# A change to a kernel

A Trainium2 kernel in raw Bass. Each change is traced through the code before it is run; then its result is given, and at the end why.

## The inputs

The reference program's inputs, by name, type and shape:

~~~text
L0_attn_x: float32 [2, 1024, 256]
L0_attn_W_K: float32 [16, 128, 256]
L0_attn_W_Q: float32 [16, 128, 256]
L0_attn_W_V: float32 [16, 128, 256]
L0_attn_W_O: float32 [256, 2048]
L0_ffn_router_weight: float32 [32, 256]
L0_ffn_e_score_correction_bias: float32 [32]
L0_ffn_gate_proj: float32 [32, 128, 256]
L0_ffn_up_proj: float32 [32, 128, 256]
L0_ffn_down_proj: float32 [32, 256, 128]
L0_ffn_shared_gate: float32 [256, 256]
L0_ffn_shared_up: float32 [256, 256]
L0_ffn_shared_down: float32 [256, 256]
~~~

## The kernel

This version passes the check below. Parts that the changes do not touch are left out, as marked.

~~~python
import concourse.bass as bass
import numpy as np
from concourse import mybir
from contextlib import ExitStack
F32 = mybir.dt.float32
F32R = mybir.dt.float32r
BF16 = mybir.dt.bfloat16
ALU = mybir.AluOpType
ACT = mybir.ActivationFunctionType
AX = mybir.AxisListType
P = 128
B, S, D = 2, 1024, 256
H, DH = 16, 128
E, I, SI = 32, 128, 256
G, TOPG, TOPK = 8, 4, 8
# ... lines 16 to 19 left out
ND = D // P
NT = S // P
NQ = 512
NC = S // NQ
BC = NQ // P
PAIRS = H // 2
EX = E + SI // I
PAIR = """
# ... lines 28 to 33 left out
START = """
# ... lines 35 to 37 left out
MIDDLE = """
# ... lines 39 to 44 left out
ROUTE = """
# ... lines 46 to 49 left out
V3.2 T3.5 X8 V3.3 T3.6 V3.4 T3.7 X9 R3.2 V3.5 V3.6 V3.7 X10 R3.3 W3.0 W3.1 X11
"""
LAST = """
# ... lines 53 to 75 stand in the diff
X_OWN = 4
ROWS = 2 * NT
TRS = 2 * (BC + NT)
BANKED = TRS + 2 * 2 * NC
NP = B * PAIRS
# ... lines 81 to 86 stand in the diff
GU = 2 * ND * I
# ... lines 88 to 99 stand in the diff
        if group:
            count[group] += 1
def count_of(order, what):
    return next(m for *item, m in walk(order) if tuple(item) == what)
# ... lines 104 to 110 stand in the diff
                              (PAIRS + 1, PAIRS + 2, SLOTS), (PAIRS + 2, PAIRS + 3, DISPATCH),
                              (PAIRS + 3, NP - 1, PAIR),
                              (NP - 1, NP, LAST)]:
# ... lines 114 to 116 left out
RUNS = runs()
X_ROUTE, X_SLOTS, X_LAST = RUNS[2][3], RUNS[3][3], RUNS[-1][3]
def each_pair(engine, pair, unroll_from=NP):
    for first, end, order, x_before in RUNS:
        b = first // PAIRS
        if end - first == 1 or first >= unroll_from:
            for p in range(first, end):
                pair(b, p, order, (p - first) * NX + x_before)
        else:
            with engine.Fori(first, end) as p:
# ... lines 127 to 145 stand in the diff
    return P * (r + 1)
def layer(nc, x, w_a, w_b, w_o, router, bias, experts, out):
    with ExitStack() as ctx:
        build(nc, ctx, x, w_a, w_b, w_o, router, bias, experts, out)
def build(nc, ctx, x, w_a, w_b, w_o, router, bias, experts, out):
    def sb(name, shape, dt=F32, until=ctx):
        return until.enter_context(nc.sbuf_tensor(name, shape, dt))
    def sem(name):
        return ctx.enter_context(nc.semaphore("s_" + name))
    ws = nc.dram_tensor("ws", [EX, P, WC], F32, kind="Internal").ap()
    xs = [nc.dram_tensor(f"xs_{b}", [TILES * P, D], F32, kind="Internal").ap() for b in range(B)]
    ys = [nc.dram_tensor(f"ys_{b}", [TILES * P, D], F32, kind="Internal").ap() for b in range(B)]
    acc = sb("acc", [P, B * NT, D])
    xT_hi = sb("xT_hi", [P, ND, B * S], F32R)
    xT_lo = sb("xT_lo", [P, ND, B * S], F32R)
    ident, ident_bf = sb("ident", [P, P]), sb("ident_bf", [P, P], BF16)
# ... lines 162 to 167 left out
    raw_a, a_hi, a_lo = sb("raw_a", [P, 1024]), sb("a_hi", [P, 1024], F32R), sb("a_lo", [P, 1024], F32R)
    raw_b, b_hi, b_lo = sb("raw_b", [P, 512]), sb("b_hi", [P, 512], F32R), sb("b_lo", [P, 512], F32R)
# ... lines 170 to 182 left out
    best, taken = sb("best", [P, NT, 8]), sb("taken", [P, NT, E])
    total, inv_total = sb("total", [P, NT]), sb("inv_total", [P, NT])
    coeff = sb("coeff", [P, NT, E])
    below, thr = sb("below", [P, E, E], BF16), sb("thr", [P, NT])
    tri, ones = sb("tri", [P, P], BF16), sb("ones", [P, P], BF16)
    chosen, seen = sb("chosen", [P, NT, E], BF16), sb("seen", [P, NT + 1, E], BF16)
    slots = [sb(f"slots{b}", [P, NT, TOPK], mybir.dt.int32) for b in range(B)]
    ck = [sb(f"ck{b}", [P, NT, TOPK]) for b in range(B)]
# ... lines 191 to 199 stand in the diff
        prob = [sb(f"prob{c}", [P, BC, NQ * (c + 1)], F32, attention) for c in range(NC)]
        pT_hi = [sb(f"pT_hi{n}", [P, NQ], F32R, attention) for n in range(3)]
        pT_lo = [sb(f"pT_lo{n}", [P, NQ], F32R, attention) for n in range(3)]
# ... lines 203 to 209 left out
    with ExitStack() as routing:
        room_b0 = [sb(f"room{n}", [P, S], F32, routing) for n in range(3)]
        counts_b0 = sb("counts", [P, (NT + 1) * E], F32, routing)
# ... lines 213 to 226 stand in the diff
    expT, counts = [expT_b0[:, :], expT_b1], [counts_b0[:, :], counts_b1]
    thr_int = slots[0][:, 0, 0:NT]
    ps_s = [ctx.enter_context(nc.psum_tensor(f"ps_s{n}", [P, S], F32)) for n in range(2)]
    ps_t = [ctx.enter_context(nc.psum_tensor(f"ps_t{n}", [P, NQ], F32)) for n in range(2)]
    ps_z = ctx.enter_context(nc.psum_tensor("ps_z", [P, NQ], F32))
    ps_x = ctx.enter_context(nc.psum_tensor("ps_x", [P, NQ], F32))
# ... lines 233 to 235 left out
    ps_y = [ps_t[1][:, :], ps_z[:, :]]
    s_const, s_load = sem("const"), [sem(f"load{n}") for n in range(B * NT // 2)]
# ... lines 238 to 246 left out
    s_pv = sem("pv")
    s_x, s_x_hi, s_x_free = sem("x"), sem("x_hi"), sem("x_free")
    s_z_hi, s_z_lo = sem("z_hi"), sem("z_lo")
    s_inv = sem("inv_sum")
    s_route, s_seen, s_slots, s_tables = sem("route"), sem("seen"), sem("slots"), sem("tables")
    s_zeroed, s_xs = sem("zeroed"), [sem(f"xs{b}") for b in range(B)]
    s_raw, s_pre = [sem(f"raw{n}") for n in range(2)], sem("pre_split")
    s_ws = [sem(f"ws{n}") for n in range(2)]
    s_ring, s_w = [sem(f"ring{n}") for n in range(RING)], sem("weights")
    s_xq, s_xT, s_xs_hi, s_xs_lo = [sem(f"xq{n}") for n in range(2)], sem("xT"), sem("xs_hi"), sem("xs_lo")
# ... lines 257 to 275 stand in the diff
        for n in range(B * NT // 2):
            b, t = divmod(2 * n, NT)
            sp.dma_start(acc[:, 2 * n:2 * n + 2, :],
                         x[b, t * P:(t + 2) * P, :].rearrange("(t p) d -> p t d", p=P))\
                .then_inc(s_load[n], 16)
        sp.dma_start(rw[:, :, :], router).then_inc(s_in, 16)
        sp.dma_start(bias_bc[:, :], bias.partition_broadcast(P)).then_inc(s_in, 16)
        for n in range(2):
            sp.dma_start(raw[n][:, :], experts[n]).then_inc(s_raw[n], 16)
            sp.sem_inc(s_ws[n], WS0)
# ... lines 286 to 291 left out
        def pair(p, now, then, count):
# ... lines 293 to 297 left out
            sp.wait_ge(s_o[1], p + O0)
            sp.dma_start(raw_o[:, 1, :], w_o[now * 2 + 1]).then_inc(s_raw_o[1], 16)
            for k in range(1, 3) if count else ():
                store_split(p * PRE + k, p, k, False)
            sp.wait_ge(s_b, p + 1)
            if then is not None:
                sp.dma_start(raw_b[:, :], w_b[then]).then_inc(s_raw_b, 16)
            sp.wait_ge(s_o[0], p + 1)
            if then is not None:
                sp.dma_start(raw_o[:, 0, :], w_o[then * 2]).then_inc(s_raw_o[0], 16)
# ... lines 308 to 315 stand in the diff
            pair(i, i, i + 1, PRE)
        pair(PAIRS - 1, PAIRS - 1, 0, PRE + 2)
# ... lines 318 to 356 stand in the diff
        pool.memset(neg_half[:, :], -0.5).then_inc(s_const, 1)
        pool.memset(zero[:, :], 0.0).then_inc(s_const, 1)
        pool.memset(ident_bf[:, :], 0.0).then_inc(s_const, 1)
        pool.memset(causal[:, :], 0.0).then_inc(s_const, 1)
        pool.wait_ge(s_const, 5)
        for m in (ident, ident_bf):
            pool.affine_select(out=m[:, :], in_=m[:, :], compare_op=ALU.not_equal, fill=1.0,
                               base=0, pattern=[[-1, P]], channel_multiplier=1).then_inc(s_const, 1)
        pool.affine_select(out=causal[:, :], in_=causal[:, :], compare_op=ALU.is_ge, fill=MASKED,
                           base=0, pattern=[[-1, P]], channel_multiplier=1).then_inc(s_const, 1)
# ... lines 367 to 376 left out
        def split_a(count):
            for part in range(2):
                at = slice(part * 512, (part + 1) * 512)
# ... lines 380 to 391 left out
        pool.memset(pL_hi[:, 0:P].bitcast(F32), 0.0).then_inc(s_const, 1)
        pool.memset(pL_lo[:, 0:P].bitcast(F32), 0.0).then_inc(s_const, 1)
        pool.memset(flat(taken), 0.0).then_inc(s_const, 1)
        pool.memset(ones[:, :], 1.0).then_inc(s_const, 1)
        pool.memset(seen[:, 0, :], 0.0).then_inc(s_const, 1)
# ... lines 397 to 405 stand in the diff
        pool.affine_select(out=tri[:, :], in_=tri[:, :], compare_op=ALU.is_gt, fill=0.0,
                           base=0, pattern=[[1, P]], channel_multiplier=-1).then_inc(s_const, 1)
        pool.affine_select(out=below[:, :, :], in_=below[:, :, :], compare_op=ALU.is_gt, fill=0.0,
                           base=0, pattern=[[1, E], [-1, E]], channel_multiplier=0).then_inc(s_const, 1)
        pool.affine_select(out=earlier[:, :, :], in_=earlier[:, :, :], compare_op=ALU.is_gt, fill=0.0,
                           base=0, pattern=[[1, G], [-1, G]], channel_multiplier=0).then_inc(s_const, 1)
        def split_v1(p, count, x_before):
            pool.wait_ge(s_x_free, x_before + X0)
# ... lines 414 to 428 left out
        def pair(b, p, order, x_before):
# ... lines 430 to 449 left out
                for k in range(1, 3):
                    pre_split(p, k, n)
                    n += 1
# ... lines 453 to 459 stand in the diff
                return
            pool.wait_ge(s_raw_b, 16 * p + 32)
            pool.wait_ge(s_x, x_before + count_of(order, ("X", X_OWN - 1, 0)) + 1)
# ... lines 463 to 470 left out
                    n += 1
        each_pair(pool, pair, PAIRS + 3)
        power(6)
# ... lines 474 to 493 stand in the diff
        pe.wait_ge(s_const, 8)
        def three(to, w_hi, w_lo, m_hi, m_lo, start, stop):
            pe.matmul(to, w_hi, m_hi, start=start, stop=False)
# ... lines 497 to 504 left out
        def project(b, n, bank, weights):
            a, what, part = PROJ[n]
# ... lines 507 to 520 left out
            else:
                at = 0 if what == "q" else ND * DH
# ... lines 523 to 528 left out
        def scores(a, r, row, x_need):
# ... lines 530 to 532 left out
            to = ps_s[r % 2]
# ... lines 534 to 542 left out
        def transpose(c, n, bank, use, rows):
            pe.wait_ge(s_bank_free, use + BANK0 - 1)
            pe.wait_ge(s_exp, rows + EXP0)
            for j in range(max(n - c * BC, 0), BC):
                last = pe.transpose(bank[:, j * P:(j + 1) * P], prob[c][:, j, n * P:(n + 1) * P],
                                    ident[:, :])
            last.then_inc(s_bank, 1)
# ... lines 550 to 585 left out
        def logits(b, c, to):
            at = slice(b * S + c * NQ, b * S + (c + 1) * NQ)
# ... lines 588 to 591 left out
        def transpose_scores(to, b):
# ... lines 593 to 595 left out
            last.then_inc(s_x, 1)
        def count_ranks(b):
            pe.wait_ge(s_seen, b + 1)
            pe.matmul(ps_x[:, 0:NT * E], ones[:, :], seen[:, 0:NT, :].rearrange("p t e -> p (t e)"),
                      start=True, stop=False)
# ... lines 601 to 607 stand in the diff
                pe.wait_ge(s_exp, NP * ROWS + EXP0 - 1 + g)
# ... lines 609 to 630 stand in the diff
                hi, lo = [weights[g][j][:, at:at + GU].rearrange("p (m d i) -> p d m i", m=2, d=ND)
                          for at in (0, WH)]
                to = ps_gu[g % 2][:, j * 2 * I:(j + 1) * 2 * I].rearrange("p (m i) -> p m i", m=2)
                for d in range(ND):
                    last = three(to, *rows[j][d], hi[:, d], lo[:, d], d == 0, d == ND - 1)
# ... lines 636 to 642 stand in the diff
            for j in range(2):
                for d in range(ND):
                    at = (j * ND + d) * P
# ... lines 646 to 648 left out
        def transpose_h(g):
            if g == 0:
                pe.wait_ge(s_bank_free, BANK0 + NP * BANKED)
            else:
                pe.wait_ge(s_hT_lo, g)
            pe.wait_ge(s_h, g + 1)
# ... lines 655 to 669 stand in the diff
                pe.wait_ge(s_z_lo, NP * 4)
            for j in range(2):
                at = slice(j * I, (j + 1) * I)
                w = weights[g][j]
                hi, lo = w[:, GU:WH], w[:, WH + GU:]
                to = ps_y[g % 2][:, 0:D] if what == "s" else ps_y[g % 2][:, j * D:(j + 1) * D]
# ... lines 676 to 691 left out
        for kind, k, n, m in walk(START):
# ... lines 693 to 697 left out
            elif kind == "X":
                half = 1 if PROJ[k][1] != "v" and PROJ[k][2] == 1 or k >= X_OWN + 6 else 0
                pe.wait_ge(s_x_free, X0 + count_of(START, ("Y", half, ND - 1)) + 1)
                project(0, k, bank, 1 if k < X_OWN + 4 else 2)
            elif kind == "R":
                scores(0, n, n, count_of(START, ("X", X_OWN + 1, 0)) + 1)
        pe.wait_ge(s_const, CONSTS)
        pe.wait_ge(s_router, 1)
# ... lines 706 to 712 stand in the diff
                    project(b if own else then, k, ps_x,
                            p + 1 if own else 2 * (p + 1) + (1 if k < X_OWN + 4 else 2))
                elif kind == "Y":
                    transpose_xn(norm_of(order, k), n, ps_x)
                elif kind == "L":
                    logits(k, n, ps_x)
                elif kind == "M":
# ... lines 720 to 725 stand in the diff
                    attend(kind, k, n, m, p, order, x_before)
        each_pair(pe, pair)
        for kind, g, _ in tail_items():
            moe(kind, g)
    @block.scalar
    def _(act):
        act.dma_start(raw_a[:, :], w_a[0]).then_inc(s_raw_a, 16)
        act.dma_start(raw_b[:, :], w_b[0]).then_inc(s_raw_b, 16)
# ... lines 734 to 739 left out
        def project(n, bank, use):
            a, what, part = PROJ[n]
# ... lines 742 to 759 left out
        def attend(kind, k, n, m, p):
# ... lines 761 to 765 left out
            elif kind == "T":
# ... lines 767 to 770 left out
                to = pL_hi[:, P:] if j == BC - 1 else pT_hi[t % 3][:, j * P:]
                act.activation(to, ps_t[m % 2][:, j * P:], ACT.Copy).then_inc(s_hi, 1)
            elif kind == "V" and n == (c + 1) * BC - 1:
                act.wait_ge(s_pv, p * TRS + m + PV0 + 1)
                act.activation(z_hi[:, :], ps_z[:, :], ACT.Copy).then_inc(s_z_hi, 1)
        def load_rows(q):
            b, i = divmod(q, PT // 2)
            if i == 0:
                act.wait_ge(s_xs[b], 16 * NT * TOPK)
            act.dma_start(xq[q % 2], xs[b][i * NQ:(i + 1) * NQ, :].rearrange("(t p) d -> p t d", p=P))\
                .then_inc(s_xq[q % 2], 16)
        def store_rows(q):
# ... lines 783 to 798 stand in the diff
                act.wait_ge(s_hT, g + 1)
# ... lines 800 to 812 stand in the diff
                act.wait_ge(s_gu, g - 1)
                act.activation(xs_hi[g % 2], ps_xT[u % 2], ACT.Copy).then_inc(s_xs_hi, 1)
                if u % 2 and u // 2 + 2 < B * PT // 2:
                    load_rows(u // 2 + 2)
        for kind, k, n, m in walk(START):
# ... lines 818 to 824 left out
        def pair(_, p, order, x_before):
            for kind, k, n, m in walk(order):
# ... lines 827 to 830 left out
                elif kind == "L":
                    act.wait_ge(s_x, x_before + m + 1)
                    act.activation(expT[k][:, n * NQ:(n + 1) * NQ], ps_x[0:E, :], ACT.Exp,
                                   scale=-1.0).then_inc(s_x_hi, 1)
                elif kind == "M":
                    act.wait_ge(s_x, x_before + m + 1)
                    act.activation(flat(score), ps_x[:, 0:NT * E], ACT.Copy).then_inc(s_x_hi, 1)
# ... lines 838 to 843 stand in the diff
                    attend(kind, k, n, m, p)
        each_pair(act, pair)
# ... lines 846 to 852 stand in the diff
        dve.sem_inc(s_x_free, X0)
        def norm(q, stage):
            k, tile = q % 2, q % (B * NC) * BC
            if stage < 2 and q < B * NC:
                dve.wait_ge(s_load[2 * q + stage], 16)
            if stage < 2:
                own = q * STATS
                for t in range(2 * stage, 2 * stage + 2):
                    dve.bn_stats(stats[:, k, t, :], acc[:, tile + t, :]).then_inc(s_stats, 1)
# ... lines 862 to 887 left out
        def xn_low(half, d, bank, use):
            at = slice(half * NQ, (half + 1) * NQ)
# ... lines 890 to 892 left out
        def project(n, bank, use):
            a, what, part = PROJ[n]
# ... lines 895 to 913 left out
        def attend(kind, k, n, m, b, p):
# ... lines 915 to 933 left out
            elif kind == "W":
                dve.wait_ge(s_bank, p * BANKED + m + 1)
                dve.wait_ge(s_inv, p * 4 + k + 1)
                for j in range(2):
                    q = 2 * n + j
                    to = acc[:, b * NT + c * BC + q, :]
# ... lines 940 to 944 left out
        def step(*instructions):
            nonlocal routed
            for instruction in instructions:
                instruction.then_inc(s_route, 1)
            routed += len(instructions)
        def ready():
            dve.wait_ge(s_route, routed)
        m4 = biased[:, :, :].rearrange("p t (g k) -> p t g k", k=E // G)
        def route(b, stage):
# ... lines 954 to 967 left out
            elif stage == 2:
                step(dve.tensor_tensor(group[:, :, :], group[:, :, :], pair_a[:, :, :], ALU.max))
                ready()
                step(dve.tensor_tensor(group[:, :, :], group[:, :, :], pair_b[:, :, :], ALU.max))
            elif stage == 3:
# ... lines 973 to 979 stand in the diff
                step(dve.tensor_tensor(above, other, this, ALU.is_gt),
                     dve.tensor_tensor(level, other, this, ALU.is_equal))
# ... lines 982 to 1017 left out
        def dispatch(b, stage):
# ... lines 1019 to 1022 left out
            wide = [r.rearrange("p (a e) -> p a e", e=E) for r in room]
            if stage == 0:
                for t in range(NT):
                    ready()
                    add = dve.tensor_tensor(seen[:, t + 1, :], seen[:, t, :], chosen[:, t, :], ALU.add)
                    if t < NT - 1:
                        step(add)
                add.then_inc(s_seen, 1)
            elif stage == 1:
                over = room[0][:, 0:E * NT].rearrange("p (e j) -> p e j", j=NT)
# ... lines 1033 to 1039 stand in the diff
                ready()
                step(dve.tensor_tensor(end[:, :], base[:, :], tiles[:, :], ALU.add))
            elif stage == 4:
# ... lines 1043 to 1067 left out
            else:
                third = (stage - 13) // 2
                j = slice(third * E, (third + 1) * E)
                done = room[third % 2][0:1, :].rearrange("p (j e) -> p j e", e=E)
# ... lines 1072 to 1074 left out
                else:
                    step(dve.reduce_sum(owner[0:1, j], done, AX.X))
                if stage == 18:
# ... lines 1078 to 1089 stand in the diff
                    dve.wait_ge(s_hT, g - 1)
                by = [t.rearrange("p (j i) -> p j i", j=2) for t in (h[g % 2], sg[g % 2])]
                dve.tensor_tensor(by[0], by[1],
                                  ps_gu[g % 2].rearrange("p (j m i) -> p j m i", j=2, m=2)[:, :, 1],
                                  ALU.mult).then_inc(s_h, 1)
            elif kind == "B":
                dve.wait_ge(s_hT_hi, g + 1)
                dve.tensor_tensor(hT_lo[g % 2], ps_hT, hT_hi[g % 2].bitcast(F32),
                                  ALU.subtract).then_inc(s_hT_lo, 1)
# ... lines 1099 to 1105 stand in the diff
                dve.wait_ge(s_xs_hi, u + 1)
                dve.tensor_tensor(xs_lo[g % 2], ps_xT[u % 2], xs_hi[g % 2].bitcast(F32),
# ... lines 1108 to 1121 stand in the diff
            if kind == "N":
                norm(k, n)
            elif kind == "Y":
# ... lines 1125 to 1131 left out
        def pair(b, p, order, x_before):
            for kind, k, n, m in walk(order):
# ... lines 1134 to 1148 left out
                elif kind == "M":
                    dve.wait_ge(s_x_hi, x_before + m + 1)
                    dve.reciprocal(flat(score), flat(score)).then_inc(s_x_free, 1)
# ... lines 1152 to 1155 left out
                elif kind == "Q":
                    dve.wait_ge(s_x_hi, x_before + m + 1)
                    dve.tensor_tensor(rooms[k][0][:, 0:E * NT].rearrange("p (e j) -> p e j", j=NT),
# ... lines 1159 to 1164 stand in the diff
                    attend(kind, k, n, m, b, p)
        each_pair(dve, pair)
        for kind, k, n in tail_items():
# ... lines 1168 to 1171 left out
def kernel(**inputs):
# ... lines 1173 to 1180 left out
    first = [w[0::2].reshape(PAIRS, P, ND * DH) for w in (wq, wk)]
    second = [w[1::2].reshape(PAIRS, P, ND * DH) for w in (wq, wk)]
# ... lines 1183 to 1190 left out
    arrays = {
# ... lines 1192 to 1197 left out
        "experts": np.concatenate([gate.reshape(EX, P, ND * I), up.reshape(EX, P, ND * I), down],
                                  axis=2),
# ... lines 1200 to 1208 left out
~~~

## The check

Each version is built for the chip and then run in the instruction-level simulator with its race detector on. The run must end, and the outputs must be finite and agree with the reference within bounds. A version can fail by a data race, a semaphore race, a deadlock, NaN or inf, wrong values, a read of memory that it has not written, or a refusal by the build. The simulator fills memory that was never written with NaN and refuses most reads of bytes that still belong to an earlier tile.

## Change 1, to the kernel above

~~~diff
--- before.py
+++ after.py
@@ -53,23 +53,10 @@
 R0.0 T0.0 T0.1 X0 R0.1 R0.2 T0.2 V0.0 T0.3 X1 R0.3 R1.0 V0.1 X2 V0.2 V0.3 T1.0 T1.1 R1.1 R1.2 W0.0
 W0.1 V1.0 R1.3 T1.2 T1.3 X3 V1.1 T1.4 V1.2 T1.5 V1.3 T1.6 V1.4 T1.7 V1.5 T2.0 V1.6 V1.7 R2.0 R2.1
 W1.0 T2.1 R2.2 W1.1 V2.0 T2.2 R2.3 T2.3 V2.1 A0 V2.2 T3.0 V2.3 T3.1 A1 W2.0 W2.1 V3.0 T3.2 V3.1
-N2.0 T3.3 T3.4 N2.1 V3.2 T3.5 V3.3 T3.6 V3.4 T3.7 V3.5 N2.2 V3.6 V3.7 N2.3 Y2.0 W3.0 W3.1 N3.0
-Y2.1 N3.1 B0 N3.2 A2 N3.3 C0 B1 Y3.0 A3 Y3.1 C1 B2 L1.0 A4 L1.1 C2 M1 B3 G1.0 A5 G1.1 C3 G1.2 B4
-A6 G1.3 C4 G1.4 B5 A7 G1.5 C5 G1.6 B6 A8 G1.7 C6 G1.8 B7 A9 G1.9 C7 K1.0 B8 A10 Q1 K1.1 K1.2 K1.3
-C8 K1.4 K1.5 K1.6 B9 A11 C9 K1.7 K1.8 K1.9 B10 A12 K1.10 K1.11 K1.12 C10 K1.13 K1.14 B11 A13 K1.15
-K1.16 C11 B12 K1.17 K1.18
+N2.0 T3.3 T3.4 N2.1 V3.2 T3.5 V3.3 T3.6 V3.4 T3.7 V3.5 N2.2 V3.6 V3.7 N2.3 Y2.0 W3.0 W3.1
 """
 def items(order):
     return [(w[0], *(int(i) for i in w[1:].split(".")), *([0] * ("." not in w))) for w in order.split()]
-def woven(order, extra):
-    result = list(order)
-    for n, item in reversed(list(enumerate(extra))):
-        result.insert((n + 1) * len(order) // (len(extra) + 1), item)
-    return result
-START, PAIR, MIDDLE = items(START), items(PAIR), items(MIDDLE)
-ROUTE, LAST = items(ROUTE), items(LAST)
-SLOTS = woven(PAIR, [("G", 0, n) for n in range(10)] + [("K", 0, 0), ("Q", 0, 0)])
-DISPATCH = woven(PAIR, [("K", 0, n) for n in range(1, 19)])
 PROJ = [(1, "q", 0), (1, "k", 0), (1, "q", 1), (1, "k", 1),
         (0, "q", 0), (0, "k", 0), (0, "q", 1), (0, "k", 1)] + [(None, "v", n) for n in range(NT // 2)]
 NX = len(PROJ)
@@ -81,6 +68,7 @@
 STATS, APPLY = 2 * BC + 1, BC + 4
 TILES = 96
 PT = TILES // 2
+WORD = 16
 BIG = 16384.0
 RING, WC = 8, 6 * D
 WH = WC // 2
@@ -88,12 +76,58 @@
 PRE = 4
 NS = B * NT
 NTASK = NS + B * PT
-TAIL = 12
-COMBINE = NS + PT + 12
+TASKS = [("s", 0, NT), ("m", 0, PT), ("m", 1, PT), ("s", 1, NT)]
+TAIL = 36
+COMBINE = NT + PT + 12
+BY_POOL = NT * TOPK // 2
+YQ, GATHERS = 4, 16
+def task(g):
+    for what, b, n in TASKS:
+        if g < n:
+            return what, b, g
+        g -= n
+def is_rows(g):
+    return NT <= g < NT + B * PT
+def step_items(n):
+    result = [("A", n + 2, 0)] * (n + 2 < NTASK) + [("C", n, 0)]
+    return result + [("E", n + 4, 0)] * is_rows(n + 4) + [("B", n + 1, 0)] * (n + 1 < NTASK)
+def after_attention():
+    extra = items("N3.0 Y2.1 N3.1 N3.2 N3.3 Y3.0 Y3.1 L1.0 L1.1 M1")
+    extra += [("G", 1, n) for n in range(10)] + [("K", 1, 0), ("Q", 1, 0)]
+    extra += [("K", 1, n) for n in range(1, 7)] + [("J", 1, 0), ("Z", 1, 0)]
+    extra += [("K", 1, n) for n in range(7, 19)]
+    result = [extra.pop(0), ("B", 0, 0)]
+    for n in range(TAIL):
+        step = step_items(n)
+        for at in (1, 3) if n < 12 else (2,):
+            if extra:
+                step.insert(at, extra.pop(0))
+        result += step
+    assert not extra
+    return result
+def tail_items():
+    result, late = [], [("F", 1, i) for i in range(BY_POOL, NT * TOPK)]
+    for n in range(TAIL, NTASK):
+        result += step_items(n)
+        if n >= COMBINE and 2 * (n - COMBINE) < NT * TOPK:
+            result += [("F", 0, 2 * (n - COMBINE)), ("F", 0, 2 * (n - COMBINE) + 1)]
+        if n >= NT + B * PT:
+            result += late[:4]
+            del late[:4]
+    return result + late
+def woven(order, extra):
+    result = list(order)
+    for n, item in reversed(list(enumerate(extra))):
+        result.insert((n + 1) * len(order) // (len(extra) + 1), item)
+    return result
+START, PAIR, MIDDLE = items(START), items(PAIR), items(MIDDLE)
+ROUTE, LAST = items(ROUTE), items(LAST) + after_attention()
+SLOTS = woven(PAIR, [("G", 0, n) for n in range(10)] + [("K", 0, 0), ("Q", 0, 0)])
+DISPATCH = woven(PAIR, [("K", 0, n) for n in range(1, 19)])
 def flat(t):
     return t[:, :, :].rearrange("p a b -> p (a b)")
 def walk(order):
-    count = {"TW": 0, "V": 0, "XYLMQ": 0}
+    count = {"TW": 0, "V": 0, "XYLMQJZ": 0}
     for kind, k, n in order:
         group = next((g for g in count if kind in g), None)
         yield kind, k, n, count.get(group)
@@ -104,7 +138,7 @@
 def t_count(k, n):
     return [0, BC, BC + NT, 2 * BC + NT][k] + n
 def uses(order):
-    return sum(kind in "XYLMQ" for kind, _, _ in order)
+    return sum(kind in "XYLMQJZ" for kind, _, _ in order)
 def runs():
     result, x_before = [], uses(START)
     for first, end, order in [(0, PAIRS - 1, PAIR), (PAIRS - 1, PAIRS, MIDDLE), (PAIRS, PAIRS + 1, ROUTE),
@@ -127,19 +161,8 @@
                 pair(b, p, order, (p - first) * NX + x_before)
 def norm_of(order, half):
     return half + B * NC if order in (ROUTE, LAST) else half
-def tail_items():
-    result = []
-    for n in range(TAIL, NTASK):
-        result += [("A", n + 2, 0)] * (n + 2 < NTASK) + [("C", n, 0)]
-        result += [("E", n + 4, 0)] * (n + 4 < NTASK) + [("B", n + 1, 0)] * (n + 1 < NTASK)
-        if n >= COMBINE and 2 * (n - COMBINE) < NT * TOPK:
-            result += [("F", 0, 2 * (n - COMBINE)), ("F", 0, 2 * (n - COMBINE) + 1)]
-    return result + [("F", 1, i) for i in range(NT * TOPK)]
-def task(g):
-    return ("s", *divmod(g, NT)) if g < NS else ("m", *divmod(g - NS, PT))
 def gathered(i):
-    tp, k, tt = i // (2 * TOPK), i // 2 % TOPK, i % 2
-    return 2 * tp + tt, k
+    return i % NT, i // NT
 def scored(k):
     return ((k + 1) // 2) % 2, (k + 1) % 2, k == 3
 def width(r):
@@ -191,9 +214,14 @@
     tiles, base, end = sb("tiles", [P, E]), sb("base", [P, E]), sb("end", [P, E])
     number_int = sb("number_int", [1, TILES], mybir.dt.int32)[:, :]
     number, owner = sb("number", [1, TILES]), sb("owner", [1, TILES])
-    owners = [sb(f"owners{b}", [1, PT], mybir.dt.int32) for b in range(B)]
+    need = sb("need", [1, TOPK], mybir.dt.int32)
+    owners = [sb(f"owners{b}", [1, TILES // WORD], mybir.dt.int32) for b in range(B)]
+    bit, gain = sb("bit", [1, TILES]), sb("gain", [1, TILES])
+    bits = sb("bits", [1, TILES // WORD])
     ends = [sb(f"ends{b}", [1, E], mybir.dt.int32) for b in range(B)]
     expT_b1, counts_b1 = raw_a[0:E, :], raw_b[:, 0:(NT + 1) * E]
+    worst_by, worst = raw_b[0:NT * TOPK, 288:288 + P], raw_b[0:NT * TOPK, 416:417]
+    worst_row, worst_of = raw_b[0:1, 424:424 + NT * TOPK], raw_b[0:1, 488:488 + TOPK]
     with ExitStack() as attention:
         split_to = [sb(f"split_to{n}", [P, WC], F32R, attention) for n in range(2)]
         raw = [sb(f"raw{n}", [P, WH], F32, attention) for n in range(2)]
@@ -213,14 +241,15 @@
         expT_b0 = sb("expT", [E, S], F32, routing)
     ring_cols = sb("ring", [P, RING * WC], F32R)
     ring = [ring_cols[:, n * WC:(n + 1) * WC] for n in range(RING)]
-    later = sb("later", [P, 6 * D])
-    room_b1 = [sb(f"late_room{n}", [P, S]) for n in range(3)]
-    yg = [sb(f"yg{n}", [P, D])[:, :] for n in range(8)]
+    later = sb("later", [P, 10 * D])
+    with ExitStack() as routing:
+        room_b1 = [sb(f"late_room{n}", [P, S], F32, routing) for n in range(3)]
+    yg = [sb(f"yg{n}", [P, D])[:, :] for n in range(GATHERS)]
     xq = [sb(f"xq{n}", [P, 4, D])[:, :, :] for n in range(2)]
-    xs_hi, xs_lo = [[sb(f"xs_{w}{n}", [P, NQ], F32R)[:, :] for n in range(2)] for w in ("hi", "lo")]
+    xs_hi, xs_lo = [[t[:, n * NQ:(n + 1) * NQ] for n in range(2)] for t in (a_hi, a_lo)]
     sg, h = [[sb(f"{w}{n}", [P, 2 * I])[:, :] for n in range(2)] for w in ("sg", "h")]
     hT_hi, hT_lo = [[sb(f"hT_{w}{n}", [P, 2 * I], F32R)[:, :] for n in range(2)] for w in ("hi", "lo")]
-    yq = [sb(f"yq{n}", [P, 4 * D])[:, :] for n in range(2)]
+    yq = [sb(f"yq{n}", [P, 4 * D])[:, :] for n in range(YQ)]
     rooms = [[r[:, :] for r in room_b0], [r[:, :] for r in room_b1]]
     rank_parts = [[rooms[b][1][:, n * NQ:(n + 1) * NQ].rearrange("p (t g h) -> p t g h", g=G, h=G)
                    for n in range(2)] for b in range(B)]
@@ -257,19 +286,21 @@
     s_gu, s_silu, s_h = sem("gu"), sem("silu"), sem("h")
     s_hT, s_hT_hi, s_hT_lo = sem("hT"), sem("hT_hi"), sem("hT_lo")
     s_y, s_y_out, s_y_add = sem("y"), sem("y_out"), sem("y_add")
-    s_ys = [sem(f"ys{n}") for n in range(2)]
-    s_yg, s_acc = [sem(f"yg{n}") for n in range(8)], sem("acc")
+    s_ys = [sem(f"ys{n}") for n in range(YQ)]
+    s_yg, s_acc = [sem(f"yg{n}") for n in range(GATHERS)], sem("acc")
+    s_pool_mul, s_pool_acc, s_need = sem("pool_mul"), sem("pool_acc"), sem("need")
     s_out = [sem(f"out{b}") for b in range(B)]
     EXP0, BANK0, PV0, X0, O0 = 2, 2, 3, 1, 1
     WS0 = 16
-    CONSTS = 24
+    CONSTS = 25 + WORD
     X_SCORES = [X0 + x_before + count_of(order, ("M", b, 0)) + 1
                 for b, (order, x_before) in enumerate([(ROUTE, X_ROUTE), (LAST, X_LAST)])]
     X_RANKS = [X0 + x_before + count_of(order, ("Q", b, 0)) + 1
                for b, (order, x_before) in enumerate([(SLOTS, X_SLOTS), (LAST, X_LAST)])]
+    X_NEED = X0 + X_LAST + count_of(LAST, ("Z", 1, 0)) + 1
     X_TOKENS = X0 + X_LAST + count_of(LAST, ("Y", 2 * NC - 1, ND - 1)) + 1
     def y_done(b, t):
-        return 2 * NS + b * TILES + t
+        return 2 * NT + b * TILES + t
     block = ctx.enter_context(nc.Block())
     @block.sync
     def _(sp):
@@ -308,8 +339,8 @@
             for k in range(3, count):
                 store_split(p * PRE + k, p, k, count > PRE and k >= count - 2)
             if count:
-                for b in range(B):
-                    to = xs[b].rearrange("(i t p) d -> i p t d", i=PAIRS, p=P)[now]
+                for rows in (*xs, ys[1]):
+                    to = rows.rearrange("(i t p) d -> i p t d", i=PAIRS, p=P)[now]
                     sp.dma_start(to, flat(taken).unsqueeze(1).to_broadcast([P, TILES // PAIRS, D]))\
                         .then_inc(s_zeroed, 16)
         with sp.Fori(0, PAIRS - 1) as i:
@@ -318,39 +349,54 @@
         with sp.Fori(0, PAIRS - 1) as i:
             pair(PAIRS + i, i, i + 1, 0)
         pair(NP - 1, PAIRS - 1, None, 0)
-        def expert_of(idx):
-            return (None, idx) if idx < 2 else divmod(idx - 2, E)
         def relay(idx):
             sp.wait_ge(s_ring[idx % RING], 16 * (idx // RING) + 16)
             sp.sem_inc(s_w, 1)
-        for idx in range(2 + B * E):
-            b, e = expert_of(idx)
+        def again(place):
+            slot = (1 - place) % RING
+            loads = sum(idx % RING == slot for idx in range(2 + E))
+            sp.wait_ge(s_ring[slot], 16 * (loads + place // RING))
+            sp.sem_inc(s_w, 1)
+        def load(slot, which):
+            sp.dma_start(ring[slot].bitcast(F32), ws[which]).then_inc(s_ring[slot], 16)
+        def until_done(b, e):
+            until = sp.value_load(ends[b][0:1, e:e + 1], min_val=0, max_val=TILES)
+            sp.wait_ge(s_y, until + y_done(b, 0))
+        for idx in range(2 + E):
             if idx == 0:
                 sp.wait_ge(s_tables, 1)
             elif idx == 3:
                 sp.wait_ge(s_pv, PV0 + NP * TRS)
-            elif idx >= RING:
-                before, gone = expert_of(idx - RING)
-                if before is None:
-                    sp.wait_ge(s_y, y_done(0, 0))
-                elif gone == E - 1:
-                    sp.wait_ge(s_y, y_done(before, TILES))
-                else:
-                    if before == 1 and gone == 0:
-                        sp.wait_ge(s_tables, 2)
-                    until = sp.value_load(ends[before][0:1, gone:gone + 1], min_val=0, max_val=TILES)
-                    sp.wait_ge(s_y, until + y_done(before, 0))
-            sp.dma_start(ring[idx % RING].bitcast(F32), ws[E + idx if b is None else e]).then_inc(s_ring[idx % RING], 16)
+            elif RING <= idx < RING + 2:
+                sp.wait_ge(s_y, y_done(0, 0))
+            elif idx >= RING + 2:
+                until_done(0, idx - 2 - RING)
+            load(idx % RING, E + idx if idx < 2 else idx - 2)
             if idx > 0:
                 relay(idx - 1)
-        relay(2 + B * E - 1)
+        relay(2 + E - 1)
+        for place in range(RING, E):
+            if place == RING:
+                sp.wait_ge(s_tables, 2)
+            until_done(1, E - 1 - (place - RING))
+            load((1 - place) % RING, E - 1 - place)
+            if place > RING:
+                again(place - 1)
+        for n in range(2):
+            until_done(1, E - 1 - (E + n - RING))
+            load((1 - E - n) % RING, E + n)
+            again(E + n - 1)
+        again(E + 1)
         for n in range(B * NT // 2):
             b, t = divmod(2 * n, NT)
-            sp.wait_ge(s_acc, (n + 1) * 2 * TOPK)
+            done = NT * TOPK - NT + t + 2
+            sp.wait_ge(s_acc, done if b == 0 else NT * TOPK + done - BY_POOL)
             sp.dma_start(out[b, t * P:(t + 2) * P, :].rearrange("(t p) d -> p t d", p=P),
                          acc[:, 2 * n:2 * n + 2, :]).then_inc(s_out[b], 16)
         for b in range(B):
             sp.wait_ge(s_out[b], 16 * NT // 2)
+        for n in range(YQ):
+            sp.wait_ge(s_ys[n], 16 * B * PT // 2 // YQ)
     @block.gpsimd
     def _(pool):
         pool.memset(ident[:, :], 0.0).then_inc(s_const, 1)
@@ -397,9 +443,13 @@
         pool.memset(tri[:, :], 1.0).then_inc(s_const, 1)
         pool.memset(below[:, :, :], 1.0).then_inc(s_const, 1)
         pool.memset(earlier[:, :, :], 1.0).then_inc(s_const, 1)
+        pool.memset(gain[:, :], 0.0).then_inc(s_const, 1)
+        for i in range(WORD):
+            pool.memset(bit[:, :].rearrange("p (w i) -> p w i", i=WORD)[:, :, i],
+                        float(2 ** (4 + i)) if i else 0.0).then_inc(s_const, 1)
         pool.iota(number_int, pattern=[[1, TILES]], base=0, channel_multiplier=0).then_inc(s_const, 1)
         pool.iota(thr_int, pattern=[[P, NT]], base=0, channel_multiplier=0).then_inc(s_const, 1)
-        pool.wait_ge(s_const, 18)
+        pool.wait_ge(s_const, 18 + 1 + WORD)
         pool.tensor_copy(number[:, :], number_int).then_inc(s_const, 1)
         pool.tensor_copy(thr[:, 1:], thr_int[:, 1:]).then_inc(s_const, 1)
         pool.memset(thr[:, 0:1], -1.0).then_inc(s_const, 1)
@@ -453,7 +503,7 @@
             if not early and p >= PAIRS + 3:
                 if p == PAIRS + 3:
                     pool.wait_ge(s_slots, 1)
-                    pool.wait_ge(s_zeroed, 16 * B * PAIRS)
+                    pool.wait_ge(s_zeroed, 16 * (B + 1) * PAIRS)
                 for i in range((p - PAIRS - 3) * 16, min((p - PAIRS - 2) * 16, NT * TOPK)):
                     scatter(0, i)
             if order is LAST:
@@ -474,20 +524,49 @@
         power(7)
         def gather(b, i):
             t, k = gathered(i)
-            i += b * NT * TOPK
-            if i >= len(yg):
-                pool.wait_ge(s_acc, i - len(yg) + 1)
+            n = (b * NT * TOPK + i) % GATHERS
             pool.indirect_dma_start(
-                yg[i % len(yg)], None, ys[b],
-                bass.IndirectOffsetOnAxis(ap=slots[b][:, t, k:k + 1], axis=0)).then_inc(s_yg[i % len(yg)], 16)
+                yg[n], None, ys[b],
+                bass.IndirectOffsetOnAxis(ap=slots[b][:, t, k:k + 1], axis=0)).then_inc(s_yg[n], 16)
+        def add(i):
+            t, k = gathered(i)
+            n = (NT * TOPK + i) % GATHERS
+            pool.wait_ge(s_yg[n], 16 * ((NT * TOPK + i) // GATHERS) + 16)
+            if i >= NT:
+                pool.wait_ge(s_pool_acc, i - NT + 1)
+            to = acc[:, NT + t, :]
+            pool.tensor_tensor(yg[n], yg[n], ck[1][:, t, k:k + 1].to_broadcast([P, D]),
+                               ALU.mult).then_inc(s_pool_mul, 1)
+            pool.wait_ge(s_pool_mul, i + 1)
+            pool.tensor_tensor(to, yg[n], to, ALU.add).then_inc(s_pool_acc, 1)
         pool.wait_ge(s_slots, 2)
         for i in range(NT * TOPK):
             scatter(1, i)
-        for b in range(B):
-            for n in range(2):
-                pool.wait_ge(s_ys[n], 16 * (b + 1) * PT // 4)
-            for i in range(NT * TOPK):
-                gather(b, i)
+        for n in range(YQ):
+            pool.wait_ge(s_ys[n], 16 * PT // 2 // YQ)
+        for i in range(NT * TOPK):
+            if i >= GATHERS:
+                pool.wait_ge(s_acc, i - GATHERS + 1)
+            gather(0, i)
+        pool.wait_ge(s_x_free, X_NEED)
+        for k in range(TOPK):
+            quad = pool.value_load(need[0:1, k:k + 1], min_val=0, max_val=TILES * P - 1) >> 9
+            for n in range(YQ):
+                pool.wait_ge(s_ys[n], (((quad + (YQ - n)) >> 2) + PT // 2 // YQ) * 16)
+            pool.sem_inc(s_need, 1)
+            for t in range(NT):
+                i = k * NT + t
+                reused = NT * TOPK + i - GATHERS
+                if i < GATHERS:
+                    pool.wait_ge(s_acc, reused + 1)
+                elif i - GATHERS < BY_POOL:
+                    pool.wait_ge(s_pool_acc, i - GATHERS + 1)
+                else:
+                    pool.wait_ge(s_acc, reused + 1 - BY_POOL)
+                gather(1, i)
+            for i in range((k - 1) * NT, k * NT):
+                if 0 <= i < BY_POOL:
+                    add(i)
     @block.tensor
     def _(pe):
         pe.sem_inc(s_pv, PV0)
@@ -601,7 +680,18 @@
             pe.matmul(ps_x[:, 0:NT * E], tri[:, :], flat(chosen), start=False, stop=True)
             pe.matmul(ps_x[:, NT * E:(NT + 1) * E], ones[:, :], seen[:, NT, :],
                       start=True, stop=True).then_inc(s_x, 1)
-        weights = {}
+        def turn(to, t, rows):
+            pe.transpose(to, t, ident[0:rows, 0:rows]).then_inc(s_x, 1)
+        weights, at_tile = {}, {}
+        def expert(b, j):
+            w, n = divmod(j, WORD)
+            if n == 0:
+                word = pe.value_load(owners[b][0:1, w:w + 1], min_val=0, max_val=2 ** (WORD + 4) - 1)
+                at_tile["word"], at_tile["expert"] = word, pe.snap(word & (E - 1))
+            else:
+                more = (at_tile["word"] >> (4 + n)) & 1
+                at_tile["expert"] = pe.snap(at_tile["expert"] + more, min_val=0, max_val=E - 1)
+            return at_tile["expert"]
         def gate_up(g):
             what, b, i = task(g)
             if g < 2:
@@ -609,22 +699,21 @@
             else:
                 pe.wait_ge(s_h, g - 1)
             if what == "s":
-                if g == 0:
-                    pe.wait_ge(s_w, 2)
-                elif g == NT:
+                if i == 0:
+                    pe.wait_ge(s_w, 2 if b == 0 else 2 + E + E - RING + 2)
+                if i == 0 and b == 1:
                     pe.wait_ge(s_x_free, X_TOKENS)
-                weights[g] = ring[0:2]
+                weights[g] = ring[0:2] if b == 0 else [ring[1], ring[0]]
                 at = slice(b * S + i * P, b * S + (i + 1) * P)
                 rows = [[(xT_hi[:, d, at], xT_lo[:, d, at]) for d in range(ND)]] * 2
             else:
                 if i == 0:
                     pe.wait_ge(s_tables, b + 1)
-                both = pe.value_load(owners[b][0:1, i:i + 1], min_val=0, max_val=E * E - 1)
-                first, second = both & (E - 1), both >> 5
-                pe.wait_ge(s_w, second + 3 + b * E)
-                at = [((e + 2 + b * E) & (RING - 1)) for e in (first, second)]
+                first, second = expert(b, 2 * i), expert(b, 2 * i + 1)
+                at = [(e + 2 if b == 0 else e * (RING - 1) + E + 1) & (RING - 1) for e in (first, second)]
                 weights[g] = [ring_cols[:, bass.ds(a * WC, WC)] for a in at]
-                pe.wait_ge(s_xs_lo, g - NS + 1)
+                pe.wait_ge(s_w, second + (3 if b == 0 else 3 + E - RING))
+                pe.wait_ge(s_xs_lo, g - NT + 1)
                 cuts = [[slice((j * ND + d) * P, (j * ND + d + 1) * P) for d in range(ND)] for j in range(2)]
                 rows = [[(xs_hi[g % 2][:, c], xs_lo[g % 2][:, c]) for c in cut] for cut in cuts]
             for j in range(2):
@@ -636,7 +725,7 @@
             last.then_inc(s_gu, 1)
         def transpose_rows(g):
             _, b, i = task(g)
-            u = g - NS
+            u = g - NT
             pe.wait_ge(s_xq[u // 2 % 2], 16 * (u // 4) + 16)
             if u >= 2:
                 pe.wait_ge(s_xs_lo, u - 1)
@@ -655,15 +744,18 @@
             for j in range(2):
                 last = pe.transpose(ps_hT[:, j * I:(j + 1) * I], h[g % 2][:, j * I:(j + 1) * I], ident[:, :])
             last.then_inc(s_hT, 1)
-        def y_free(engine, g):
-            if g >= NS + 2:
-                engine.wait_ge(s_y_out, g - NS - 1)
-            elif g >= 2:
-                engine.wait_ge(s_y_add, g - 1)
+        def y_free(g):
+            if g < 2:
+                return
+            what, b, i = task(g - 2)
+            if what == "s":
+                pe.wait_ge(s_y_add, b * NT + i + 1)
+            else:
+                pe.wait_ge(s_y_out, b * PT + i + 1)
         def down(g):
             what, _, _ = task(g)
             pe.wait_ge(s_hT_lo, g + 1)
-            y_free(pe, g)
+            y_free(g)
             if g == 0:
                 pe.wait_ge(s_bank_free, BANK0 + NP * BANKED)
             elif g == 1:
@@ -706,7 +798,7 @@
         def pair(b, p, order, x_before):
             then = 1 if order is MIDDLE else b
             for kind, k, n, m in walk(order):
-                if kind in "XYLMQ":
+                if kind in "XYLMQJZ":
                     pe.wait_ge(s_x_free, x_before + m + X0)
                 if kind == "X":
                     own = k < X_OWN
@@ -720,6 +812,11 @@
                     transpose_scores(ps_x, k)
                 elif kind == "Q":
                     count_ranks(k)
+                elif kind == "J":
+                    pe.wait_ge(s_slots, k + 1)
+                    turn(ps_x[0:NT * TOPK, 0:P], best[:, :, :].rearrange("p t k -> p (t k)"), P)
+                elif kind == "Z":
+                    turn(ps_x[0:1, 0:NT * TOPK], worst, NT * TOPK)
                 elif kind in "ABCE":
                     moe(kind, k)
                 else:
@@ -783,16 +880,16 @@
             b, i = divmod(q, PT // 2)
             act.wait_ge(s_y_out, 2 * q + 2)
             act.dma_start(ys[b][i * NQ:(i + 1) * NQ, :].rearrange("(t p) d -> p t d", p=P),
-                          yq[q % 2].rearrange("p (t d) -> p t d", d=D)).then_inc(s_ys[q % 2], 16)
+                          yq[q % YQ].rearrange("p (t d) -> p t d", d=D)).then_inc(s_ys[q % YQ], 16)
         def moe(kind, g):
             what, b, i = task(g)
-            u = g - NS
+            u = g - NT
             if kind == "A":
                 act.wait_ge(s_gu, g + 1)
                 act.activation(sg[g % 2].rearrange("p (j i) -> p j i", j=2),
                                ps_gu[g % 2].rearrange("p (j m i) -> p j m i", j=2, m=2)[:, :, 0],
                                ACT.Silu).then_inc(s_silu, 1)
-                if g == NT:
+                if g == 0:
                     for q in range(2):
                         load_rows(q)
             elif kind == "B":
@@ -800,13 +897,14 @@
                 if g >= 2:
                     act.wait_ge(s_y, 2 * g - 2)
                 act.activation(hT_hi[g % 2], ps_hT, ACT.Copy).then_inc(s_hT_hi, 1)
-                if u >= 2 and u % 2 == 0:
+                if 2 <= u <= B * PT and u % 2 == 0:
                     store_rows(u // 2 - 1)
             elif kind == "C" and what == "m":
                 act.wait_ge(s_y, 2 * g + 2)
-                if u >= 4 and u % 2 == 0:
-                    act.wait_ge(s_ys[u // 2 % 2], 16 * (u // 4))
-                act.activation(yq[u // 2 % 2][:, u % 2 * NQ:(u % 2 + 1) * NQ], ps_y[g % 2],
+                q = u // 2
+                if q >= YQ and u % 2 == 0:
+                    act.wait_ge(s_ys[q % YQ], 16 * (q // YQ))
+                act.activation(yq[q % YQ][:, u % 2 * NQ:(u % 2 + 1) * NQ], ps_y[g % 2],
                                ACT.Copy).then_inc(s_y_out, 1)
             elif kind == "E":
                 act.wait_ge(s_xT, u + 1)
@@ -838,6 +936,12 @@
                 elif kind == "Q":
                     act.wait_ge(s_x, x_before + m + 1)
                     act.activation(counts[k], ps_x[:, 0:(NT + 1) * E], ACT.Copy).then_inc(s_x_hi, 1)
+                elif kind == "J":
+                    act.wait_ge(s_x, x_before + m + 1)
+                    act.activation(worst_by, ps_x[0:NT * TOPK, 0:P], ACT.Copy).then_inc(s_x_hi, 1)
+                elif kind == "Z":
+                    act.wait_ge(s_x, x_before + m + 1)
+                    act.activation(worst_row, ps_x[0:1, 0:NT * TOPK], ACT.Copy).then_inc(s_x_hi, 1)
                 elif kind in "ABCE":
                     moe(kind, k)
                 elif kind in "RTVW":
@@ -846,7 +950,6 @@
         for kind, g, _ in tail_items():
             if kind != "F":
                 moe(kind, g)
-        store_rows(B * PT // 2 - 1)
     @block.vector
     def _(dve):
         dve.sem_inc(s_bank_free, BANK0)
@@ -973,7 +1076,7 @@
                 if b == 0:
                     for n in range(2):
                         dve.wait_ge(s_ws[n], 16 * (EX // 2) + WS0)
-                    dve.wait_ge(s_zeroed, 16 * B * PAIRS)
+                    dve.wait_ge(s_zeroed, 16 * (B + 1) * PAIRS)
                 above, level = rank_parts[b]
                 other = group[:, :, :].unsqueeze(2).to_broadcast([P, NT, G, G])
                 this = group[:, :, :].unsqueeze(3).to_broadcast([P, NT, G, G])
@@ -1033,7 +1136,7 @@
                 dve.wait_ge(s_x_free, X_RANKS[b])
                 step(dve.reduce_sum(tiles[:, :], over, AX.X))
             elif stage == 2:
-                step(dve.tensor_tensor(wide[1], below[:, :, :],
+                step(dve.tensor_tensor(wide[1], below[:, :, :] if b == 0 else below[:, :, :].rearrange("p a e -> p e a"),
                                        tiles[:, :].unsqueeze(1).to_broadcast([P, E, E]), ALU.mult))
             elif stage == 3:
                 step(dve.reduce_sum(base[:, :], wide[1], AX.X))
@@ -1078,12 +1181,23 @@
                     ready()
                     step(dve.tensor_scalar(owner[:, :], owner[:, :], E - 1.0, None, ALU.min))
                     ready()
-                    by = owner[:, :].rearrange("p (i j) -> p i j", j=2)
-                    dve.scalar_tensor_tensor(owners[b][:, :], by[:, :, 1], float(E), by[:, :, 0],
-                                             ALU.mult, ALU.add).then_inc(s_tables, 1)
+                    step(dve.tensor_tensor(gain[:, 1:], owner[:, 1:], owner[:, 0:TILES - 1], ALU.subtract))
+                    ready()
+                    step(dve.tensor_tensor(gain[:, 1:], gain[:, 1:], bit[:, 1:], ALU.mult))
+                    ready()
+                    step(dve.reduce_sum(bits[:, :], gain[:, :].rearrange("p (w i) -> p w i", i=WORD), AX.X))
+                    ready()
+                    dve.tensor_tensor(owners[b][:, :], bits[:, :],
+                                      owner[:, :].rearrange("p (w i) -> p w i", i=WORD)[:, :, 0],
+                                      ALU.add).then_inc(s_tables, 1)
+        written = {}
+        def last_write(b, t, signal, count):
+            if (b, t) in written:
+                dve.wait_ge(*written[b, t])
+            written[b, t] = signal, count
         def moe(kind, g):
             what, b, i = task(g)
-            u = g - NS
+            u = g - NT
             if kind == "A":
                 dve.wait_ge(s_silu, g + 1)
                 if g >= 2:
@@ -1099,7 +1213,10 @@
             elif kind == "C" and what == "s":
                 if g == 0:
                     dve.wait_ge(s_bank_free, BANK0 + NP * BANKED)
+                if b == 1 and i == 0:
+                    dve.wait_ge(s_pool_acc, BY_POOL)
                 dve.wait_ge(s_y, 2 * g + 2)
+                last_write(b, i, s_y_add, b * NT + i + 1)
                 to = acc[:, b * NT + i, :]
                 dve.tensor_tensor(to, ps_y[g % 2][:, 0:D], to, ALU.add).then_inc(s_y_add, 1)
             elif kind == "E":
@@ -1108,14 +1225,12 @@
                                   ALU.subtract).then_inc(s_xs_lo, 1)
         def combine(b, i):
             t, k = gathered(i)
-            i += b * NT * TOPK
-            if i == 0:
-                dve.wait_ge(s_y_add, NS)
-            dve.wait_ge(s_yg[i % len(yg)], 16 * (i // len(yg)) + 16)
-            if i >= 2:
-                dve.wait_ge(s_acc, i - 1)
+            at = b * NT * TOPK + i
+            done = at if b == 0 else at - BY_POOL
+            dve.wait_ge(s_yg[at % GATHERS], 16 * (at // GATHERS) + 16)
+            last_write(b, t, s_acc, done + 1)
             to = acc[:, b * NT + t, :]
-            dve.scalar_tensor_tensor(to, yg[i % len(yg)], ck[b][:, t, k:k + 1], to,
+            dve.scalar_tensor_tensor(to, yg[at % GATHERS], ck[b][:, t, k:k + 1], to,
                                      ALU.mult, ALU.add).then_inc(s_acc, 1)
         for kind, k, n, m in walk(START):
             bank = [ps_x, ps_z][(m or 0) % 2]
@@ -1159,6 +1274,16 @@
                                       counts[k][:, NT * E:].unsqueeze(2).to_broadcast([P, E, NT]),
                                       thr[:, :].unsqueeze(1).to_broadcast([P, E, NT]),
                                       ALU.is_gt).then_inc(s_x_free, 1)
+                elif kind == "J":
+                    dve.wait_ge(s_x_hi, x_before + m + 1)
+                    dve.tensor_reduce(worst, worst_by, AX.X, ALU.min).then_inc(s_x_free, 1)
+                elif kind == "Z":
+                    dve.wait_ge(s_x_hi, x_before + m + 1)
+                    step(dve.tensor_reduce(worst_of, worst_row.rearrange("p (t k) -> p k t", k=TOPK),
+                                           AX.X, ALU.min))
+                    ready()
+                    dve.tensor_scalar(need[:, :], worst_of, -1.0, BIG,
+                                      ALU.mult, ALU.add).then_inc(s_x_free, 1)
                 elif kind in "ABCE":
                     moe(kind, k)
                 else:
~~~

### Trace

1. The diff in order.
- LAST loses its woven tail. `TASKS` becomes shared b0, routed b0, routed b1, shared b1. New builders are `after_attention` and `step_items`, with kinds J and Z; `tail_items` is rewritten.
- `gathered` becomes `i % NT, i // NT`.
- SBUF: `owners` shrinks; `need`, `bit`, `gain` and `bits` are new; the `worst*` views lie in `raw_b`; `later` is 10*D; `room_b1` is scoped; `yg` has 16 tiles; `xs_hi/xs_lo` lie over `a_hi/a_lo`; `yq` has 4.
- Semaphores: 4 `s_ys`, 16 `s_yg`, `s_pool_mul`, `s_pool_acc`, `s_need`; `CONSTS` is 41.
- SP: zeroes `ys[1]`, reloads the ring in reverse for b1, new output counts.
- Pool: bit memsets, round-wise gathers, its own adds.
- PE: packed expert words, J/Z transposes, new `y_free`.
- ACT: store and load timing. DVE: packed owners, J/Z, `last_write`.

2. Space. After the ring, the old total was 6+12+8+8+8+4+4+8 = 58 KiB (`later`, rooms, `yg`, `xq`, `xs`, `sg/h`, `hT`, `yq`). The new total is 10+16+8+4+4+16 = 58 KiB, since the rooms share with `yg`. The small tiles add under 500 bytes (768+24+32, less 336). Growth is negligible.

3. Does `yg` overwrite `room_b1` too early? The first `gather(0, i)` follows `s_ys[n] >= 16 * PT // 2 // YQ` = 96, six stores on each of four semaphores. Store 23 is issued at B56, step 55. DVE finished K1.18 inside LAST, before step 36, and B56's chain passes through later DVE increments. The room reads are ordered first.

4. Do `xs_hi/xs_lo` overwrite `a_hi/a_lo` under a projection? The first E is g=8, at step 4, and ACT waits `s_xT`. The Trainium skill states that matmuls complete in program order, so earlier projections have read their operands. Reuse waits `s_gu >= g-1`, which covers gate_up(g-2), issued earlier in the same step. DVE writes `xs_lo` after `s_xs_hi`. Closed.

5. Constants. One gain memset and 16 bit memsets make 17; 24+17 = 41 and the pool's wait is 35. Both agree.

6. Packed owners. Could an owner step by two? `thr[0] = -1` gives every expert at least one tile, so differences are 0 or 1. Bit i weighs 2^(4+i), from 32 to 2^19, above the five-bit start. The sum is under 2^20, exact in fp32, and `(word >> (4 + n)) & 1` reads it back. For b1 the transposed `below` reverses the experts' bases, while counting finished ends yields place 0, 1, ... Thus e is the place there.

7. Ring. The b0 loads are idx 0..33, slot idx%8; experts 24..31 end in slots 2..7,0,1. For place p the slot is (1-p)%8, and `e * 7 + 33 & 7` is the same: place 0 gives 1 (expert 31), place 7 gives 2 (expert 24).
Place 8 reloads slot 1 after expert 31's b1 end. `again(8)` waits 16*(5+1) = 96: slot 1 had five loads and this is the sixth. `again(33)` waits 16*(5+4), and slot 0 has places 9, 17, 25, 33.
`s_w` ends at 34+26 = 60, and PE's shared wait is 2+32+24+2 = 60. Place 8 waits 35, its own relay. Place 0 waits only 27 although expert 31 is relay 34: does this race? At most 95 tiles are filled (64 + 31), so tile 95 of b0 clamps to expert 31 and waited `s_w >= 34` earlier on PE. Closed.

8. Can reloads deadlock? Every expert has a tile, and `again(p)` comes only after the wait for place p-7, so that place ends at least six tiles before. At A(n+2), C(n-1) has completed 2n tiles and the need is at most 2n-1. For A104, place 25 must end at or before tile 90; C101 completed 92. Both shared reloads can proceed.

9. J and Z. J transposes `best` as [128,64] into 64 partitions of `ps_x`; ACT copies to `raw_b` columns 288..415, beyond counts at 0..287. `worst` is 416, `worst_row` 424..487, `worst_of` 488..495: disjoint. Each kind increments `s_x`, `s_x_hi` and `s_x_free` once, so Z's PE wait includes J's reduce. `X_NEED` is Z's own count and no later such item exists. The `s_slots` stage and `best`'s contents lie in left-out lines; J follows K1.6.

10. Gather rounds. `need[k]` is the largest slot over all tokens for choice k, and `>> 9` gives the 512-row store. The stores on semaphore n up to quad q number (q+4-n)>>2: q=0 gives 1,0,0,0; q=23 gives 6 each; six b0 stores are added. Store q needs a `yq` write that waits `s_ys[q % 4] >= 16*(q//4)`, so one store per semaphore is in flight and a count cannot be met by another store.

11. Does a gather race later `ys[1]` stores? By the rows it names, no: the wait covers every named quad. Zeroing `ys[1]` makes the remaining rows written, and `s_zeroed` waits are raised to 384 = 16*3*8 in both pool and DVE. If the detector counted the indirect source as the whole tensor it would object; the printed lines do not show that.

12. `yg` reuse. `gather(1, 0)` waits `s_acc >= 49`, the reader of b0 item 48. `gather(1, 16)` waits `s_pool_acc >= 1`, with adds 0..7 issued in round 1. Item 40 waits 25..., issued in round 4. Item 48 waits `s_acc >= 65`, the first DVE combine of b1, whose gather 32 is already issued. No cycle appears: DVE's C104 waits 32 pool adds, while the last b1 store comes at B104, in step 103, before it.

13. Accumulation. Pool add i waits its multiply and add i-8 on the same t. DVE's tail updates touch b1's acc only after `s_pool_acc >= 32`, and `last_write` orders same-tile updates. The operands are SBUF, legal for GpSimd. Output for b0 waits 58+t and for b1 90+t, the last-choice combines. ACT stores all 48 quads, the last at u=96, so the removed trailing store is covered.

14. Weighing. The riskiest new access is the early gather of `ys[1]`, closed by the computed `s_ys` waits and the zeroing. Register pressure, the left-out dispatch stages and the detector's treatment of indirect reads remain open, but no printed line leads to a failure. The forecast is a pass.

Verdict before the run: it passes the check (chance of passing: 64 in 100).

### Result

The version passed the check. It also gave the right result on a Trainium2 chip.

## Why change 1 passed

A near version was refused by the build:

~~~text
ValueError: I-2301: Engine Pool is invalid for TensorScalarPtr instruction. Must be DVE. A scalar_tensor_tensor runs only on the Vector engine (DVE), and the compiler refuses the program. Use nc.vector.scalar_tensor_tensor
  line 172, in layer: build(nc, ctx, x, w_a, w_b, w_o, router, bias, experts, out)
  line 398, in build: @block.gpsimd
  line 564, in _: add(i)
  line 536, in add: pool.scalar_tensor_tensor(to, yg[n], ck[1][:, t, k:k + 1], to,
~~~

From that version to this one (the hunks that bear on the fault; 9 others are left out):

~~~diff
--- before.py
+++ after.py
@@ -289,5 +289,5 @@
     s_ys = [sem(f"ys{n}") for n in range(YQ)]
     s_yg, s_acc = [sem(f"yg{n}") for n in range(GATHERS)], sem("acc")
-    s_pool_acc = sem("pool_acc")
+    s_pool_mul, s_pool_acc, s_need = sem("pool_mul"), sem("pool_acc"), sem("need")
     s_out = [sem(f"out{b}") for b in range(B)]
     EXP0, BANK0, PV0, X0, O0 = 2, 2, 3, 1, 1
@@ -534,6 +536,8 @@
                 pool.wait_ge(s_pool_acc, i - NT + 1)
             to = acc[:, NT + t, :]
-            pool.scalar_tensor_tensor(to, yg[n], ck[1][:, t, k:k + 1], to,
-                                      ALU.mult, ALU.add).then_inc(s_pool_acc, 1)
+            pool.tensor_tensor(yg[n], yg[n], ck[1][:, t, k:k + 1].to_broadcast([P, D]),
+                               ALU.mult).then_inc(s_pool_mul, 1)
+            pool.wait_ge(s_pool_mul, i + 1)
+            pool.tensor_tensor(to, yg[n], to, ALU.add).then_inc(s_pool_acc, 1)
         pool.wait_ge(s_slots, 2)
         for i in range(NT * TOPK):
~~~

The place most exposed was `add(i)`, the new Pool accumulation into batch 1's `acc`. It needs yg·ck + acc, and the near version wrote that as one `pool.scalar_tensor_tensor(...)`. The build stopped there: "Engine Pool is invalid for TensorScalarPtr instruction. Must be DVE." That rule comes from the message.

The passing lines use two instructions. `pool.tensor_tensor(yg[n], yg[n], ck[1][:, t, k:k + 1].to_broadcast([P, D]), ALU.mult)` scales in place, and a second `tensor_tensor` adds into `to`. The skill page describes `TENSOR_TENSOR` on GPSIMD, and every operand is in SBUF. The split creates a read after write of `yg[n]`, held by the new `s_pool_mul` and `pool.wait_ge(s_pool_mul, i + 1)`.

Around the pair, `s_yg[n]` shows that the gather landed, `s_pool_acc >= i - NT + 1` orders two adds to one token tile, and reuse of the gather slot waits `s_pool_acc >= i - GATHERS + 1`. DVE stays off batch 1's `acc` tail updates until `s_pool_acc >= BY_POOL`, which is 32. The `scalar_tensor_tensor` left in `combine` runs on DVE.

The refusal names only the Pool instruction; whether the near version had any later fault is not run.

The trace in hindsight. Step 13 came nearest: "The operands are SBUF, legal for GpSimd". It tested memory only and did not ask whether the instruction form may run on Pool, the point that the near version's refusal turns on; it did name the wait on the multiply. Steps 10 and 12 close the early gather and slot-reuse risks.

Recounted: 58 KiB on both sides, 41 constants, 60 on `s_w`, 96 on slot 1, 384 on `s_zeroed`, 58+t and 90+t all hold.

Step 9 rested on left-out lines for `best` and the `s_slots` stage. The pass settles step 11's doubt about the indirect source for this checker, and step 14's about registers and the dispatch stages.

To carry over. When accumulation work moves from the Vector engine to Pool, check that each instruction form is allowed on Pool as well as its operands' memory; if a fused `scalar_tensor_tensor` becomes two `tensor_tensor`, check the wait between the halves.
